# Moving the transpose of the normalised rows to another PSUM bank and to an earlier point in the attention pipeline's steps

A Trainium2 kernel in raw Bass, reviewed for correctness before it was run.

## The reference

~~~python
import numpy as np
import jax
import jax.numpy as jnp
def _softmax(x, axis=-1):
    return jax.nn.softmax(x, axis=axis)
def _gelu(x):
    return jax.nn.gelu(x, approximate=True)
def _silu(x):
    return jax.nn.silu(x)
def _sigmoid(x):
    return jax.nn.sigmoid(x)
def _layernorm(x, axis=-1, eps=1e-05):
    m = jnp.mean(x, axis=axis, keepdims=True)
    v = jnp.var(x, axis=axis, keepdims=True)
    return (x - m) / jnp.sqrt(v + eps)
def _scatter_add(tgt, idx, src, axis=0):
    return tgt.at[idx].add(src)
def _segment_sum(src, seg, n):
    return jax.ops.segment_sum(src, seg, n)
kernel_name = 'mk_flamingo_gated_d1_seqx_r4_f09ae3'
def setup_inputs(seed: int=0):
    np.random.seed(seed)
    _w = jnp.asarray
    def _rec_inputs():
        import jax
        import jax.numpy as jnp
        _rk = jax.random.key(seed)
        x = 7.22e-05 + 1 * jax.random.normal(jax.random.fold_in(_rk, 1), (8, 256, 256), jnp.float32)
        _lenS = 256 - jax.random.randint(jax.random.fold_in(_rk, 7), (8,), 0, max(1, 256 // 4) + 1, jnp.int32)
        _lenS2 = 77 - jax.random.randint(jax.random.fold_in(_rk, 8), (8,), 0, max(1, 77 // 4) + 1, jnp.int32)
        _ctx_1024P = jax.random.normal(jax.random.fold_in(_rk, 11), (8, 16, 256), jnp.float32)
        _ctx_1024c = jax.random.dirichlet(jax.random.fold_in(_rk, 511), 0.3 * jnp.ones((16,), jnp.float32), (8, 77))
        _ctx_1024t = jnp.einsum('bsk,bkd->bsd', _ctx_1024c, _ctx_1024P)
        _ctx_1024t = _ctx_1024t * jax.lax.rsqrt(jnp.mean(jnp.square(_ctx_1024t)) + 1e-12) * 0.953939
        ctx_1024 = 4.13588e-05 + 0.999923 * (_ctx_1024t + 0.3 * jax.random.normal(jax.random.fold_in(_rk, 611), (8, 77, 256), jnp.float32))
        _validS = jnp.arange(256)[None, :] < _lenS[:, None]
        _validS2 = jnp.arange(77)[None, :] < _lenS2[:, None]
        _causal = jnp.tril(jnp.ones((256, 256), dtype=bool))
        mask_BxS2_bf0 = jnp.logical_not(jnp.ones((8, 77), dtype=bool))
        _g = jax.random.normal(jax.random.fold_in(_rk, 9001), (2, 1), jnp.float32)
        _g = jnp.sign(_g) * jnp.maximum(jnp.abs(_g), 1.0) + (_g == 0) * 1.0
        g_xattn = _g[0]
        g_ffn = _g[1]
        return (x, ctx_1024, mask_BxS2_bf0, g_xattn, g_ffn)
    x, ctx_1024, mask_BxS2_bf0, g_xattn, g_ffn = _rec_inputs()
    def _L0_xattn_setup():
        import jax, jax.numpy as jnp
        import numpy as np
        DIM = 256
        N_HEAD = 16
        BS, QLEN, KLEN = (4, 512, 512)
        key = jax.random.key(seed)
        ks = jax.random.split(key, 12)
        s = 1.0 / np.sqrt(DIM)
        inp = {'q_in': jax.random.normal(ks[0], (BS, QLEN, DIM), jnp.float32), 'k_in': jax.random.normal(ks[1], (BS, KLEN, DIM), jnp.float32), 'v_in': jax.random.normal(ks[2], (BS, KLEN, DIM), jnp.float32), 'key_padding_mask': jnp.zeros((BS, KLEN), dtype=bool), 'Wq': jax.random.normal(ks[3], (DIM, DIM), jnp.float32) * s, 'bq': jnp.zeros((DIM,), jnp.float32), 'Wk': jax.random.normal(ks[4], (DIM, DIM), jnp.float32) * s, 'bk': jnp.zeros((DIM,), jnp.float32), 'Wv': jax.random.normal(ks[5], (DIM, DIM), jnp.float32) * s, 'bv': jnp.zeros((DIM,), jnp.float32), 'Wo': jax.random.normal(ks[6], (DIM, DIM), jnp.float32) * s, 'bo': jnp.zeros((DIM,), jnp.float32)}
        return inp
    _L0_xattn_all = _L0_xattn_setup()
    _L0_xattn_in = {k: v for k, v in _L0_xattn_all.items() if k in ('Wq', 'bq', 'Wk', 'bk', 'Wv', 'bv', 'Wo', 'bo')}
    del _L0_xattn_all
    def _L0_ffn_setup():
        import jax, jax.numpy as jnp
        import numpy as np
        TOP_K = 2
        key = jax.random.key(seed)
        ks = jax.random.split(key, 6)
        B, S, H, F, E = (4, 512, 256, 1024, 8)
        x = jax.random.normal(ks[0], (B, S, H), dtype=jnp.float32)
        gate_w = jax.random.normal(ks[1], (E, H), dtype=jnp.float32) * 0.02
        W1 = jax.random.normal(ks[2], (E, H, F), dtype=jnp.float32) * (1.0 / np.sqrt(H))
        b1 = jnp.zeros((E, F), dtype=jnp.float32)
        W2 = jax.random.normal(ks[3], (E, F, H), dtype=jnp.float32) * (1.0 / np.sqrt(F))
        b2 = jnp.zeros((E, H), dtype=jnp.float32)
        sW1 = jax.random.normal(ks[4], (H, F), dtype=jnp.float32) * (1.0 / np.sqrt(H))
        sb1 = jnp.zeros((F,), dtype=jnp.float32)
        sW2 = jax.random.normal(ks[5], (F, H), dtype=jnp.float32) * (1.0 / np.sqrt(F))
        sb2 = jnp.zeros((H,), dtype=jnp.float32)
        return {'x': x, 'gate_w': gate_w, 'W1': W1, 'b1': b1, 'W2': W2, 'b2': b2, 'sW1': sW1, 'sb1': sb1, 'sW2': sW2, 'sb2': sb2}
    _L0_ffn_all = _L0_ffn_setup()
    _L0_ffn_in = {k: v for k, v in _L0_ffn_all.items() if k in ('gate_w', 'W1', 'b1', 'W2', 'b2', 'sW1', 'sb1', 'sW2', 'sb2')}
    del _L0_ffn_all
    return {'x': x, 'ctx_1024': ctx_1024, 'mask_BxS2_bf0': mask_BxS2_bf0, 'g_xattn': g_xattn, 'g_ffn': g_ffn, 'L0_xattn_Wq': _L0_xattn_in['Wq'], 'L0_xattn_bq': _L0_xattn_in['bq'], 'L0_xattn_Wk': _L0_xattn_in['Wk'], 'L0_xattn_bk': _L0_xattn_in['bk'], 'L0_xattn_Wv': _L0_xattn_in['Wv'], 'L0_xattn_bv': _L0_xattn_in['bv'], 'L0_xattn_Wo': _L0_xattn_in['Wo'], 'L0_xattn_bo': _L0_xattn_in['bo'], 'L0_ffn_gate_w': _L0_ffn_in['gate_w'], 'L0_ffn_W1': _L0_ffn_in['W1'], 'L0_ffn_b1': _L0_ffn_in['b1'], 'L0_ffn_W2': _L0_ffn_in['W2'], 'L0_ffn_b2': _L0_ffn_in['b2'], 'L0_ffn_sW1': _L0_ffn_in['sW1'], 'L0_ffn_sb1': _L0_ffn_in['sb1'], 'L0_ffn_sW2': _L0_ffn_in['sW2'], 'L0_ffn_sb2': _L0_ffn_in['sb2']}
def reference(x, ctx_1024, mask_BxS2_bf0, g_xattn, g_ffn, L0_xattn_Wq, L0_xattn_bq, L0_xattn_Wk, L0_xattn_bk, L0_xattn_Wv, L0_xattn_bv, L0_xattn_Wo, L0_xattn_bo, L0_ffn_gate_w, L0_ffn_W1, L0_ffn_b1, L0_ffn_W2, L0_ffn_b2, L0_ffn_sW1, L0_ffn_sb1, L0_ffn_sW2, L0_ffn_sb2):
    import jax
    import jax.numpy as jnp
    def _L0_xattn_ref(q_in, k_in, v_in, key_padding_mask, Wq, bq, Wk, bk, Wv, bv, Wo, bo):
        import jax, jax.numpy as jnp
        import numpy as np
        DIM = 256
        N_HEAD = 16
        BS, QLEN, KLEN = (4, 512, 512)
        bs, q_len, _ = q_in.shape
        k_len = k_in.shape[1]
        h = N_HEAD
        d = DIM // h
        q = (q_in @ Wq + bq).reshape(bs, q_len, h, d).transpose(0, 2, 1, 3)
        k = (k_in @ Wk + bk).reshape(bs, k_len, h, d).transpose(0, 2, 1, 3)
        v = (v_in @ Wv + bv).reshape(bs, k_len, h, d).transpose(0, 2, 1, 3)
        score = jnp.einsum('bhqd,bhkd->bhqk', q, k) / jnp.sqrt(jnp.float32(d))
        mask = key_padding_mask[:, None, None, :]
        score = jnp.where(mask, jnp.float32(-1e+30), score)
        attn = jax.nn.softmax(score, axis=-1)
        out = jnp.einsum('bhqk,bhkd->bhqd', attn, v).transpose(0, 2, 1, 3).reshape(bs, q_len, DIM)
        return out @ Wo + bo
    def _L0_ffn_ref(x, gate_w, W1, b1, W2, b2, sW1, sb1, sW2, sb2):
        import jax, jax.numpy as jnp
        import numpy as np
        TOP_K = 2
        B, S, H = x.shape
        E = gate_w.shape[0]
        x_flat = x.reshape(-1, H)
        logits = x_flat @ gate_w.T
        probs = jax.nn.softmax(logits.astype(jnp.float32), axis=-1)
        top_w, sel = jax.lax.top_k(probs, TOP_K)
        top_w = top_w / jnp.sum(top_w, axis=-1, keepdims=True)
        combine = jnp.sum(jax.nn.one_hot(sel, E, dtype=top_w.dtype) * top_w[..., None], axis=1)
        combine = combine.astype(x.dtype)
        h = jax.nn.gelu(jnp.einsum('th,ehf->tef', x_flat, W1) + b1[None], approximate=False)
        y = jnp.einsum('tef,efh->teh', h, W2) + b2[None]
        out = jnp.einsum('teh,te->th', y, combine)
        sh = jax.nn.gelu(x_flat @ sW1 + sb1, approximate=False)
        out = out + sh @ sW2 + sb2
        return out.reshape(B, S, H)
    x = x + jnp.tanh(g_xattn[0]) * _L0_xattn_ref(_layernorm(x, axis=-1), ctx_1024, ctx_1024, mask_BxS2_bf0, L0_xattn_Wq, L0_xattn_bq, L0_xattn_Wk, L0_xattn_bk, L0_xattn_Wv, L0_xattn_bv, L0_xattn_Wo, L0_xattn_bo)
    x = x + jnp.tanh(g_ffn[0]) * _L0_ffn_ref(_layernorm(x, axis=-1), L0_ffn_gate_w, L0_ffn_W1, L0_ffn_b1, L0_ffn_W2, L0_ffn_b2, L0_ffn_sW1, L0_ffn_sb1, L0_ffn_sW2, L0_ffn_sb2)
    return x
_drawn_inputs = setup_inputs
def setup_inputs(seed=0):
    import zlib
    import numpy as np
    out = dict(_drawn_inputs(seed))
    spreads = {'L0_xattn_bq': (0.0, 0.1),
     'L0_xattn_bk': (0.0, 0.1),
     'L0_xattn_bv': (0.0, 0.1),
     'L0_xattn_bo': (0.0, 0.1),
     'L0_ffn_b1': (0.0, 0.1),
     'L0_ffn_b2': (0.0, 0.1),
     'L0_ffn_sb1': (0.0, 0.1),
     'L0_ffn_sb2': (0.0, 0.1)}
    factors = {}
    for name, (base, spread) in spreads.items():
        noise = np.random.default_rng([zlib.crc32(name.encode()), seed]).standard_normal(out[name].shape)
        drawn = base * np.exp(spread * noise) if base else spread * noise
        out[name] = jnp.asarray(drawn.astype(out[name].dtype))
    for name, factor in factors.items():
        out[name] = (out[name] * factor).astype(out[name].dtype)
    return out
~~~

## The kernel before

This version passed the check below.

Parts that the change does not touch are left out, as marked.

~~~python
from contextlib import ExitStack
import concourse.bass as bass
from concourse import mybir
F32 = mybir.dt.float32
F32R = mybir.dt.float32r
BF16 = mybir.dt.bfloat16
I32 = mybir.dt.int32
U8 = mybir.dt.uint8
ALU = mybir.AluOpType
ACT = mybir.ActivationFunctionType
AX_X = mybir.AxisListType.X
P = 128
EPS = 1e-5
MASKED = -4e30
FAR = 99.0
def each(engine, first, end, body):
    if end - first == 1:
        body(first)
    elif end > first:
        with engine.Fori(first, end) as i:
            body(i)
def in_pairs(engine, first, end, body):
# ... lines 23 to 32 left out
):
    B, SQ, D = x.shape
    SK = ctx.shape[1]
    H = 16
    DH = D // H
    E, _, F = W1.shape
    NT = B * SQ // P
    TB = SQ // P
    C = D // P
    FC = F // P
    HC = H // C
    CTX = B * SK
    SCALE = float(DH) ** -0.5
    HK = H * SK
    CHUNKS, NPAIR = [], 0
# ... lines 48 to 51 left out
    NCH = len(CHUNKS)
    PARTS = ((0, 4), (4, 8), (8, NCH))
    FIRST = 4
    SPREAD = ((0, NCH // 2), (NCH // 2, NCH))
    assert (P, TB, C, HC * DH) == (128, 2, 2, P) and MASKED * SCALE == -1e30
    TOP = 2
    NA = NT // 2 + 1
    NB = NT - NA
    NR = (TOP * NT * P + E * (P - 1)) // P
    TILES = NA + NR + NB
    R0, R1 = NA, NA + NR
    PH = E + 2
    rows = nc.dram_tensor("routed_x", (NR * P, D), F32, kind="Internal").ap()
    routed_y = nc.dram_tensor("routed_y", (NR * P, D), F32, kind="Internal").ap()
# ... lines 66 to 73 left out
    with ExitStack() as stack:
        def sb(name, shape, dt=F32, where=stack):
            return where.enter_context(nc.sbuf_tensor(name, shape, dt))
        def sem(name):
            return stack.enter_context(nc.semaphore(name))
# ... lines 79 to 86 left out
        stage2 = sb("stage2", [P, FC, D])
        ident = sb("ident", [P, P])
        ones = sb("ones", [P, P], BF16)
        before = sb("before", [P, P], BF16)
# ... lines 91 to 121 left out
        NCT = (CTX + P - 1) // P
# ... lines 123 to 141 left out
        nw = a("nw", [P, 3, NT])
        xn = a("xn", [P, D])
        xnT = a("xnT", [P, C, P])
        qTh = a("qTh", [P, C, P], F32R)
        qTl = a("qTl", [P, C, P], F32R)
# ... lines 147 to 165 left out
        TE = [P, NT, E]
# ... lines 167 to 186 left out
        ps = stack.enter_context(nc.psum_tensor("ps", [P, 8, 512], F32))
        HG = (6, 6, 4)
# ... lines 189 to 193 left out
        spread_bank = (6, 7, 3, 4, 6, 7, 6, 6)
        p_in = ps[:, 5, 0:D]
        p_l = ps[:, 5, 0:E]
        p_wo = ps[:, 6, 0:D]
        p_o = ps[:, 7, 0:H * (DH + 1)].rearrange("p (h d) -> p h d", d=DH + 1)
        k_banks, v_banks = (0, 1, 2, 7), (3, 4, 6, 7)
# ... lines 200 to 204 left out
        names = """consts copies_set x_in0 x_in1 ctx_in wk_in wv_in wq_in wo_in bk_in bq_in mask_in gate_w_in bv_in bo_in zero_set rows_zeroed gate_tanh
            ctxT_ps ctxT_sb kT_ps kT_sb kT_lo gates_in v_ps v_sb mask_set gT_ps gT_sb
            ln_stats ln_mv ln_log ln_rstd ln_newton far_set
            kd_ready xn_ready xnT_ps xnT_sb q_ps q_hi q_sb s_ps s_max p_sub p_exp pt_ps pt_sb pv_part v_spread_ps v_spread
            o_sum o_norm oT_ps oT_sb wo_ps x1_mid x1_done st2_done mv2_done ln2_log r2_done
            nw_a nw_b nw_c nw_d x2_ready x2_out x2T_ps x2T_sb l_ps l_sb
            route tiles_set chosen_set rank_ps share_in share_tanh tables_set slots_set scattered
# ... lines 212 to 214 left out
        S = {n: sem(n) for n in names}
# ... lines 216 to 221 left out
        def _(sp):
# ... lines 223 to 235 left out
            def load_rows(i, parity, kind):
                if not isinstance(i, int) or i >= 2:
                    sp.wait_ge(S["xT_ps"], i - 1)
                if kind == "routed":
                    src = rows_v[bass.ds(i - R0, 1)].rearrange("o p d -> (o p) d")
                else:
                    src = x2[:, bass.ds(i if kind == "early" else i - NR, 1), :].rearrange("p o d -> p (o d)")
                sp.dma_start(xrow[:, parity, :], src).then_inc(xrow_in[parity], 16)
            each(sp, 0, NA, keep_x2)
# ... lines 245 to 248 left out
            SHARE = -(-NR // NB)
# ... lines 250 to 268 left out
        def _(pool):
# ... lines 270 to 273 left out
            sW1_v, sW2_v = chunked(sW1), chunked(sW2)
            pool.memset(ident[:], 0.0).then_inc(S["consts"], 1)
            pool.memset(ones[:], 1.0).then_inc(S["consts"], 1)
            pool.memset(before[:], 1.0).then_inc(S["consts"], 1)
# ... lines 278 to 281 left out
            pool.wait_ge(S["consts"], 7)
            pool.affine_select(out=ident[:], in_=ident[:], compare_op=ALU.not_equal, fill=1.0, base=0,
                               pattern=[[-1, P]], channel_multiplier=1).then_inc(S["consts"], 1)
            pool.affine_select(out=before[:], in_=before[:], compare_op=ALU.is_gt, fill=0.0, base=0,
# ... lines 286 to 310 left out
            def key_diag(b):
                pool.wait_ge(S["kT_lo"], C if (b + 1) * SK <= CTX // 2 else 2 * C)
                if b >= 2:
                    pool.wait_ge(S["s_ps"], TB * (b - 1))
# ... lines 315 to 422 left out
            for t in range(NT):
                for k in range(TOP):
# ... lines 425 to 427 left out
                    ).then_inc(g_in[t // 2], 16)
        @block.tensor
        def _(pe):
            mm = nc.tensor.matmul
            pe.wait_ge(S["consts"], 8)
            pe.wait_ge(S["ctx_in"], 32)
            for k in range(NCT):
                n = min(P, CTX - k * P)
                dst = ps[:, k, :]
                for c in range(C):
                    last = nc.tensor.transpose(dst[:, c * P:c * P + n], ctx_r[0:n, k, c * P:(c + 1) * P],
                                               ident[0:n, 0:n])
                last.then_inc(S["ctxT_ps"], 1)
            pe.wait_ge(S["wk_in"], 16)
            pe.wait_ge(S["ctxT_sb"], NCT)
            HALF = CTX // 2
# ... lines 444 to 447 left out
                                  ctxT[:, ci, n * HALF:(n + 1) * HALF], start=ci == 0, stop=ci == C - 1)
                    last.then_inc(S["kT_ps"], 1)
            def values(batches):
                for b in batches:
                    dst = ps[0:SK, v_banks[b // 2], :]
                    for ci in range(C):
                        last = mm(dst[:, (b % 2) * D:(b % 2 + 1) * D], ctxT[:, ci, b * SK:(b + 1) * SK], wv[:, ci, :],
                                  start=ci == 0, stop=ci == C - 1)
                    if b % 2:
                        last.then_inc(S["v_ps"], 1)
            def turn_gate():
                for c in range(C):
                    last = nc.tensor.transpose(ps[:, 7, c * E:(c + 1) * E], gate_r[:, c * P:(c + 1) * P],
                                               ident[0:E, 0:E])
                last.then_inc(S["gT_ps"], 1)
            def turn_rows(i, parity):
                pe.wait_ge(xrow_in[parity], 8 * (i - parity) + 16)
                for c in range(C):
                    last = nc.tensor.transpose(p_x[:, c, :], xrow[:, parity, c * P:(c + 1) * P], ident[:])
                last.then_inc(S["xT_ps"], 1)
            def turn_hidden(i):
                for n in range(2):
                    pe.wait_ge(S["h_act"], 2 * i + n + 1)
                    for c in range(FC // 2):
                        last = nc.tensor.transpose(p_hT[:, n, c, :], hid[:, n, c * P:(c + 1) * P], ident[:])
                    last.then_inc(S["hT_ps"], 1)
            def up(i, p, s):
                pe.wait_ge(S["w1_ready"], p + 1)
                pe.wait_ge(S["xT_lo"], i + 1)
                for n in range(2):
                    if not isinstance(i, int) or i >= 1:
                        pe.wait_ge(S["h_add"], 2 * i - 1 + n)
                    part = lambda w, c: w[:, bass.ds(s, 1), c, n * (F // 2):(n + 1) * (F // 2)].rearrange(
                        "p o f -> p (o f)")
                    for c in range(C):
                        mm(p_h[:, n, :], xTh[:, c, :], part(w1l, c), start=c == 0, stop=False)
                        mm(p_h[:, n, :], xTh[:, c, :], part(w1h, c), start=False, stop=False)
                        last = mm(p_h[:, n, :], xTl[:, c, :], part(w1h, c), start=False, stop=c == C - 1)
                    last.then_inc(S["h_ps"], 1)
            def down(i, p, s):
                pe.wait_ge(S["w2_ready"], p + 1)
                if not isinstance(i, int) or i >= 1:
                    pe.wait_ge(S["y_sum"], i)
                for c in range(FC):
                    if c % (FC // 2) == 0:
                        pe.wait_ge(S["hT_lo"], 2 * i + 1 + c // (FC // 2))
                    part = lambda n: w2hl[:, bass.ds(s, 1), c, 0:n].rearrange("p o f -> p (o f)")
                    mm(p_y, hTh[:, c, :], part(2 * D), start=c == 0, stop=False)
                    last = mm(p_y[:, 0:D], hTl[:, c, :], part(D), start=False, stop=c == FC - 1)
                last.then_inc(S["y_ps"], 1)
            def norm_in(t):
                pe.wait_ge(S["xn_ready"], t + 1)
                for c in range(C):
                    last = nc.tensor.transpose(p_in[:, c * P:(c + 1) * P], xn[:, c * P:(c + 1) * P], ident[:])
                last.then_inc(S["xnT_ps"], 1)
            def queries(t):
                pe.wait_ge(S["xnT_sb"], t + 1)
                for co in range(C):
                    for ci in range(C):
                        last = mm(p_in[:, co * P:(co + 1) * P], wq[:, ci, co * P:(co + 1) * P], xnT[:, ci, :],
                                  start=ci == 0, stop=ci == C - 1)
                last.then_inc(S["q_ps"], 1)
            def scores(t):
                if not isinstance(t, int) or t >= 1:
                    pe.wait_ge(S["p_sub"], t)
                pe.wait_ge(S["q_sb"], t + 1)
                b = t // TB
                pe.wait_ge(S["kd_ready"], 2 * C * (b + 1))
                for c, h0, h1, n, col in score_parts:
                    dst = ps[:, n, col:col + (h1 - h0) * SK]
                    for q, keys in ((qTh, kdl), (qTh, kdh), (qTl, kdh)):
                        mm(dst, q[:, c, :], keys[:, bass.ds(b % 2, 1), c, h0:h1, :].rearrange("p o h k -> p (o h k)"),
                           start=keys is kdl, stop=False)
                    masked = mask_bf[0:1, bass.ds(b * SK, SK)].unsqueeze(1).to_broadcast([1, h1 - h0, SK])
                    last = mm(dst, ones_bf[0:1, :], masked, start=False, stop=True)
                last.then_inc(S["s_ps"], 1)
            def spread(q):
                pair, (j0, j1) = q // 2, SPREAD[q % 2]
                first = CHUNKS[j0][2]
                wide = CHUNKS[j1 - 1][2] + CHUNKS[j1 - 1][1] - CHUNKS[j1 - 1][0] - first
                out_v = ps[:, spread_bank[q], 0:2 * wide * (DH + 1)].rearrange("p (b n d) -> p b n d", b=2, d=DH + 1)
                for j in range(j0, j1):
                    h0, h1, at, n = CHUNKS[j]
                    key0 = j * P % SK
                    last = mm(out_v[0:n, :, at - first:at - first + h1 - h0, :],
                              copies[:].rearrange("k o q -> k (o q)")[:, key0:key0 + n],
                              vals[:, 2 * pair:2 * pair + 2, h0:h1, :], start=True, stop=True)
                last.then_inc(S["v_spread_ps"], 1)
            def turn_probs(t, g):
                if g == 0:
                    pe.wait_ge(S["p_exp"], t + 1)
                    if not isinstance(t, int) or t >= 1:
                        pe.wait_ge(S["pt_sb"], 3 * t)
                if g == 2:
                    pe.wait_ge(S["pt_sb"], 3 * t + 1)
                j0, j1 = PARTS[g]
                for j in range(j0, j1):
                    n = CHUNKS[j][3]
                    last = nc.tensor.transpose(ps[0:n, part_bank[g], (j - j0) * P:(j - j0 + 1) * P],
                                               front[:, j * P:j * P + n], ident[:])
                last.then_inc(S["pt_ps"], 1)
            def attend(t, j0, j1):
                if j0 == 0:
                    if not isinstance(t, int) or t >= 1:
                        pe.wait_ge(S["o_norm"], t)
                    mm(p_o, zeros_bf[:, 0:P], zeros_bf[:].rearrange("o (h d) -> o h d", d=DH + 1),
                       start=True, stop=False)
                g = [n for n, (a0, a1) in enumerate(PARTS) if a0 < j1 <= a1][0]
                pe.wait_ge(S["pt_sb"], 3 * t + g + 1)
                for j in range(j0, j1):
                    h0, h1, at, n = CHUNKS[j]
                    last = mm(p_o[:, h0:h1, :], probT[0:n, j, :],
                              spread_v[0:n, bass.ds(t // TB, 1), at:at + h1 - h0, :].rearrange("k o n d -> k (o n) d"),
                              start=False, stop=j == NCH - 1)
                if j1 == PARTS[g][1]:
                    last.then_inc(S["pv_part"], 1)
            def turn_heads(t):
                pe.wait_ge(S["o_norm"], t + 1)
                if not isinstance(t, int) or t >= 1:
                    pe.wait_ge(S["x1_mid"], t)
                for c in range(C):
                    last = nc.tensor.transpose(p_wo[:, c * P:(c + 1) * P], o_n[:, c * P:(c + 1) * P], ident[:])
                last.then_inc(S["oT_ps"], 1)
            def project(t):
                pe.wait_ge(S["oT_sb"], t + 1)
                for c in range(C):
                    last = mm(p_wo, oT[:, c, :], wo[:, c, :], start=c == 0, stop=c == C - 1)
                last.then_inc(S["wo_ps"], 1)
            def turn_x2(t):
                pe.wait_ge(S["x2_ready"], t + 1)
                for c in range(C):
                    last = nc.tensor.transpose(p_in[:, c * P:(c + 1) * P], x2row[:, c * P:(c + 1) * P], ident[:])
                last.then_inc(S["x2T_ps"], 1)
            def route_logits(t):
                pe.wait_ge(S["x2T_sb"], t + 1)
                for c in range(C):
                    last = mm(p_l, x2T[:, c, :], gateT[:, c, :], start=c == 0, stop=c == C - 1)
                last.then_inc(S["l_ps"], 1)
            def step(t):
                known = isinstance(t, int)
                ok = lambda u: not known or 0 <= u < NT
                if ok(t - 3):
                    pe.wait_ge(S["q_sb"], t + 2 if ok(t + 1) else NT)
                    route_logits(t - 3)
                if known and t == 0:
                    pe.wait_ge(S["v_spread"], 2)
                    spread(4)
                    spread(5)
                if known and t == 1:
                    spread(6)
                if known and t == 2:
                    pe.wait_ge(S["x1_mid"], 1)
                    spread(7)
                if ok(t + 1):
                    scores(t + 1)
                if known and t in (0, 1, 2):
                    pe.wait_ge(S["v_spread"], (6, 7, 8)[t])
                if known and t == NT - 1:
                    pe.wait_ge(S["l_sb"], t - 2)
                    turn_rows(0, 0)
                if ok(t):
                    turn_probs(t, 0)
                    turn_probs(t, 1)
                if ok(t - 1):
                    turn_heads(t - 1)
                if ok(t - 2):
                    if ok(t - 3):
                        pe.wait_ge(S["l_sb"], t - 2)
                    if known and t == NT - 1:
                        pe.wait_ge(S["xT_lo"], 1)
                    turn_x2(t - 2)
                if ok(t):
                    turn_probs(t, 2)
                    attend(t, 0, 4)
                if ok(t + 2):
                    if ok(t - 2):
                        pe.wait_ge(S["x2T_sb"], t - 1)
                    norm_in(t + 2)
                if ok(t):
                    attend(t, 4, 6)
                if ok(t + 2):
                    queries(t + 2)
                if ok(t - 1):
                    project(t - 1)
                if ok(t):
                    attend(t, 6, 8)
                    attend(t, 8, NCH)
                if known and t == NT - 1:
                    up(0, 0, 0)
            pe.wait_ge(S["wv_in"], 16)
            values((0, 1))
            norm_in(0)
            pe.wait_ge(S["wq_in"], 16)
            queries(0)
            pe.wait_ge(S["kT_lo"], 2 * C)
            values(range(2, B))
            pe.wait_ge(S["q_sb"], 1)
            norm_in(1)
            pe.wait_ge(S["mask_set"], 2)
            scores(0)
            queries(1)
            pe.wait_ge(S["gate_w_in"], 16)
            pe.wait_ge(S["v_sb"], B // 2)
            turn_gate()
            pe.wait_ge(S["gT_sb"], 1)
            pe.wait_ge(S["copies_set"], 1)
            for q in range(4):
                spread(q)
            pe.wait_ge(S["wo_in"], 16)
            step(0)
            step(1)
            step(2)
            each(pe, 3, NT - 2, step)
            for t in range(NT - 2, NT + 3):
                step(t)
            def places():
                pe.wait_ge(S["chosen_set"], 1)
                mm(p_place, before[:], chosen[:], start=True, stop=False)
                for u in range(NT):
                    last = mm(p_place[:, u + 1:NT + 1, :], ones[:],
                              chosen[:, u:u + 1, :].to_broadcast([P, NT - u, E]), start=False, stop=u == NT - 1)
                last.then_inc(S["rank_ps"], 1)
            def phase_at(i):
                if isinstance(i, int) and i < R0:
                    return 0, 0
                if isinstance(i, int) and i >= R1:
                    return PH - 1, (PH - 1) % 2
                p = pe.value_load(phase_of[0:1, bass.ds(i, 1)], min_val=0, max_val=PH - 1)
                return p, p % 2
            def tile(i, parity, now=None, last=None, between=None):
                known = isinstance(i, int)
                turn_hidden(i - 1)
                if not known or i < TILES:
                    up(i, *(now or phase_at(i)))
                if between:
                    between()
                if not known or i < TILES - 1:
                    turn_rows(i + 1, 1 - parity)
                down(i - 1, *(last or phase_at(i - 1)))
            pe.wait_ge(S["l_sb"], NT)
            turn_rows(1, 1)
            tile(1, 1, (0, 0), (0, 0), places)
            in_pairs(pe, 2, R0, lambda i, parity: tile(i, parity, (0, 0), (0, 0)))
            pe.wait_ge(S["tables_set"], 2)
            tile(R0, R0 % 2)
            in_pairs(pe, R0 + 1, TILES - 1, tile)
            tile(TILES - 1, (TILES - 1) % 2)
            tile(TILES, TILES % 2)
        @block.scalar
        def _(act):
            act.dma_start(gates[:, 0:1], g_xattn.partition_broadcast(P)).then_inc(S["gates_in"], 16)
            act.dma_start(gates[:, 1:2], g_ffn.partition_broadcast(P)).then_inc(S["gates_in"], 16)
            by_chunk = lambda v: v.rearrange("(c p) -> p c", p=P)
            act.dma_start(bkT[:], by_chunk(bk), allow_slow_non_contiguous=True).then_inc(S["bk_in"], 16)
            act.wait_ge(S["gates_in"], 32)
            act.activation(tgate[:], gates[:], ACT.Tanh).then_inc(S["gate_tanh"], 1)
            act.preload_act_table_set("natural_log_exp_and_others")
            act.dma_start(mask_u8[:], mask.rearrange("b k -> (b k)").unsqueeze(0)).then_inc(S["mask_in"], 16)
            act.dma_start(bqT[:], by_chunk(bq), allow_slow_non_contiguous=True).then_inc(S["bq_in"], 16)
            act.wait_ge(S["bk_in"], 16)
            def keys_hi(m):
                act.wait_ge(S["kT_ps"], m + 1)
                n, co = m // C, m % C
                act.activation(kTh[:, co, n * CTX // 2:(n + 1) * CTX // 2], ps[:, k_banks[m], 0:CTX // 2],
                               ACT.Identity, bias=bkT[:, co:co + 1]).then_inc(S["kT_sb"], 1)
            def deviations(part, t0, t1):
                act.wait_ge(S["ln_mv"], t1)
                act.activation(lnv[:, t0:t1], mv[:, t0:t1, 1], ACT.Ln, bias=eps[:, 0:1]).then_inc(S["ln_log"], 1)
                act.wait_ge(S["ln_log"], part + 1)
                act.activation(rstd[:, t0:t1], lnv[:, t0:t1], ACT.Exp, scale=-0.5).then_inc(S["ln_rstd"], 1)
            def norm_in(t):
                act.wait_ge(S["xnT_ps"], t + 1)
                act.activation(xnT[:].rearrange("p c q -> p (c q)"), p_in, ACT.Copy).then_inc(S["xnT_sb"], 1)
            def queries(t):
                act.wait_ge(S["q_ps"], t + 1)
                if not isinstance(t, int) or t >= 1:
                    act.wait_ge(S["s_ps"], t)
                for c in range(C):
                    last = act.activation(qTh[:, c, :], p_in[:, c * P:(c + 1) * P], ACT.Identity, bias=bqT[:, c:c + 1])
                last.then_inc(S["q_hi"], 1)
            def exponent(t):
                act.wait_ge(S["p_sub"], t + 1)
                act.activation(front[:, 0:H * SK], front[:, 0:H * SK], ACT.Exp, scale=SCALE).then_inc(S["p_exp"], 1)
            def turned_probs(t, g):
                act.wait_ge(S["pt_ps"], 3 * t + g + 1)
                if not isinstance(t, int) or t >= 1:
                    act.wait_ge(S["pv_part"], 3 * t + g - 2)
                j0, j1 = PARTS[g]
                act.activation(probT[:, j0:j1, :], ps[:, part_bank[g], 0:(j1 - j0) * P].rearrange(
                    "p (j q) -> p j q", q=P), ACT.Copy).then_inc(S["pt_sb"], 1)
            def turned_heads(t):
                act.wait_ge(S["oT_ps"], t + 1)
                act.activation(oT[:].rearrange("p c q -> p (c q)"), p_wo, ACT.Copy).then_inc(S["oT_sb"], 1)
            def rows_hi(i):
                act.wait_ge(S["xT_ps"], i + 1)
                act.activation(xTh[:], p_x, ACT.Copy).then_inc(S["xT_hi"], 1)
            def turned_x2(t):
                act.wait_ge(S["x2T_ps"], t + 1)
                if not isinstance(t, int) or t >= 1:
                    act.wait_ge(S["l_ps"], t)
                act.activation(x2T[:].rearrange("p c q -> p (c q)"), p_in, ACT.Copy).then_inc(S["x2T_sb"], 1)
            def deviation(t):
                act.wait_ge(S["mv2_done"], t + 1)
                act.activation(lnv2[:], mv2[:, 1:2], ACT.Ln, bias=eps[:, 0:1]).then_inc(S["ln2_log"], 1)
                act.activation(nw2[:, 0:1], mv2[:, 1:2], ACT.Identity, bias=neg_eps[:, 0:1], scale=-0.5
                               ).then_inc(S["nw_a"], 1)
                act.wait_ge(S["ln2_log"], t + 1)
                act.activation(r2[:], lnv2[:], ACT.Exp, scale=-0.5).then_inc(S["r2_done"], 1)
                act.wait_ge(S["r2_done"], t + 1)
                act.activation(nw2[:, 1:2], r2[:], ACT.Square).then_inc(S["nw_b"], 1)
                act.wait_ge(S["nw_b"], t + 1)
                act.wait_ge(S["nw_a"], t + 1)
                act.activation(nw2[:, 2:3], nw2[:, 1:2], ACT.Identity, scale=nw2[:, 0:1], bias=one_half[:, 0:1]
                               ).then_inc(S["nw_c"], 1)
                act.wait_ge(S["nw_c"], t + 1)
                act.activation(nw2[:, 3:4], nw2[:, 2:3], ACT.Copy, scale=r2[:, 0:1]).then_inc(S["nw_d"], 1)
            def step(t):
                ok = lambda u: not isinstance(t, int) or 0 <= u < NT
                if isinstance(t, int) and t == NT - 1:
                    rows_hi(0)
                if ok(t):
                    turned_probs(t, 0)
                    turned_probs(t, 1)
                if ok(t - 1):
                    turned_heads(t - 1)
                if ok(t - 2):
                    turned_x2(t - 2)
                if ok(t):
                    turned_probs(t, 2)
                if ok(t + 2):
                    norm_in(t + 2)
                    queries(t + 2)
                if ok(t + 1):
                    exponent(t + 1)
                if ok(t - 1):
                    deviation(t - 1)
            for m in range(C):
                keys_hi(m)
            deviations(0, 0, FIRST)
            for m in range(C, 2 * C):
                keys_hi(m)
            norm_in(0)
            act.wait_ge(S["bq_in"], 16)
            queries(0)
            norm_in(1)
            deviations(1, FIRST, NT)
            queries(1)
            exponent(0)
            step(0)
            step(1)
            each(act, 2, NT - 2, step)
            for t in range(NT - 2, NT + 2):
                step(t)
            def hidden_hi(i):
                for n in range(2):
                    act.wait_ge(S["hT_ps"], 2 * i + n + 1)
                    act.activation(hTh[:, n * (FC // 2):(n + 1) * (FC // 2), :], p_hT[:, n, :, :],
                                   ACT.Copy).then_inc(S["hT_hi"], 1)
            def gelu(i):
                for n in range(2):
                    act.wait_ge(S["h_add"], 2 * i + n + 1)
                    act.activation(hid[:, n, :], hid[:, n, :], ACT.Gelu).then_inc(S["h_act"], 1)
            def store_y(i):
                act.wait_ge(S["y_sum"], i + 1)
                act.dma_start(y_v[bass.ds(i - R0, 1)].rearrange("o p d -> (o p) d"), yrow[:]).then_inc(S["y_stored"], 16)
            def tile(i, store=False):
                known = isinstance(i, int)
                if not known or i >= 1:
                    hidden_hi(i - 1)
                if store:
                    store_y(i - 2)
                if not known or i < TILES:
                    gelu(i)
                if not known or i < TILES - 1:
                    rows_hi(i + 1)
            tile(0)
            tile(1)
            act.wait_ge(S["share_in"], 1)
            act.activation(lead[:, 1, :], lead[:, 0, :], ACT.Tanh, scale=0.5).then_inc(S["share_tanh"], 1)
            each(act, 2, R0 + 2, tile)
            each(act, R0 + 2, R1 + 2, lambda i: tile(i, True))
            each(act, R1 + 2, TILES - 1, tile)
            tile(TILES - 1)
            tile(TILES)
        @block.vector
        def _(dve):
# ... lines 834 to 842 left out
            ts(iota_far[:], iota_i[:], -FAR, None, ALU.add).then_inc(S["far_set"], 1)
            dve.tensor_copy(copies[:], ident[0:SK, 0:SK].unsqueeze(1).to_broadcast([SK, 3, SK])
                            ).then_inc(S["copies_set"], 1)
            for k in range(NCT):
# ... lines 847 to 885 left out
            def row(ap, t):
                return ap[:, bass.ds(t, 1), :].rearrange("p o d -> p (o d)")
            def norm_in(t):
                if not isinstance(t, int) or t >= 1:
                    dve.wait_ge(S["xnT_ps"], t)
                ts(xn[:], row(xres, t), row(mv, t)[:, 0:1], col(rstd, t), ALU.subtract, ALU.mult
                   ).then_inc(S["xn_ready"], 1)
            def queries_lo(t):
                dve.wait_ge(S["q_hi"], t + 1)
                for c in range(C):
                    last = stt(qTl[:, c, :], p_in[:, c * P:(c + 1) * P], bqT[:, c:c + 1], qTh[:, c, :].bitcast(F32),
                               ALU.add, ALU.subtract)
                last.then_inc(S["q_sb"], 1)
# ... lines 899 to 919 left out
            def spread_out(q):
# ... lines 921 to 923 left out
                wide = CHUNKS[j1 - 1][2] + CHUNKS[j1 - 1][1] - CHUNKS[j1 - 1][0] - first
                full = wide if CHUNKS[j1 - 1][3] == P else CHUNKS[j1 - 1][2] - first
                src = ps[:, spread_bank[q], 0:2 * wide * (DH + 1)].rearrange("p (b n d) -> p b n d", b=2, d=DH + 1)
                for n, a0, a1 in ((P, 0, full), (CHUNKS[-1][3], full, wide)):
                    if a0 < a1:
                        last = tt(spread_v[0:n, 2 * pair:2 * pair + 2, first + a0:first + a1, :], src[0:n, :, a0:a1, :],
                                  pairmask[0:n, first + a0:first + a1].unsqueeze(1).unsqueeze(3).to_broadcast(
                                      [n, 2, a1 - a0, DH + 1]), ALU.mult)
                last.then_inc(S["v_spread"], 1)
            def residual(t):
                dve.wait_ge(S["wo_ps"], t + 1)
                stt(row(xres, t), p_wo, tgate[:, 0:1], row(xres, t), ALU.mult, ALU.add).then_inc(S["x1_mid"], 1)
                dve.wait_ge(S["x1_mid"], t + 1)
                stt(row(xres, t), bo_bc[:], tgate[:, 0:1], row(xres, t), ALU.mult, ALU.add).then_inc(S["x1_done"], 1)
                met(dve)
# ... lines 939 to 967 left out
            def step(t):
# ... lines 969 to 971 left out
                if ok(t - 3):
                    keep_logits(t - 3)
                if isinstance(t, int) and t == NT - 1:
                    rows_lo(0)
                if isinstance(t, int) and t == NT:
                    add_b1(0, 0)
                for q in {0: (4, 5), 1: (6,), 2: (7,)}.get(t, ()) if isinstance(t, int) else ():
                    spread_out(q)
                if ok(t + 1):
# ... lines 981 to 987 left out
                if ok(t + 3):
                    norm_in(t + 3)
                if ok(t):
                    normalise(t)
# ... lines 992 to 996 left out
            newton(0, 0, FIRST)
            norm_in(0)
            for m in range(C, 2 * C):
                keys_lo(m)
# ... lines 1001 to 1005 left out
            queries_lo(0)
            norm_in(1)
            values(1)
            dve.wait_ge(S["x_in1"], 16)
# ... lines 1010 to 1018 left out
            score_sub(0)
            norm_in(2)
            newton(1, FIRST, NT)
            dve.wait_ge(S["gate_tanh"], 1)
# ... lines 1023 to 1053 left out
            def result(i, s, kind):
# ... lines 1055 to 1057 left out
                if kind == "routed":
                    if not isinstance(i, int) or i > R0:
                        dve.wait_ge(S["y_stored"], 16 * (i - R0))
                if kind == "late" and i == R1:
                    dve.wait_ge(S["y_stored"], 16 * NR)
                tt(yrow[:], p_y[:, D:2 * D], ysum[:], ALU.add).then_inc(S["y_sum"], 1)
                if kind != "routed":
                    t = i if kind == "early" else i - NR
                    dve.wait_ge(S["y_sum"], i + 1)
                    if isinstance(t, int) and t == NT - 1:
                        dve.wait_ge(S["out_ready"], NT)
                    stt(row(xres, t), yrow[:], tgate[:, 1:2], row(xres, t), ALU.mult, ALU.add
                        ).then_inc(S["y_done"], 1)
            def phase_at(i):
                if isinstance(i, int) and i < R0:
                    return 0
                if isinstance(i, int) and i >= R1:
                    return (PH - 1) % 2
                return dve.value_load(phase_of[0:1, bass.ds(i, 1)], min_val=0, max_val=PH - 1) % 2
            def combine(t):
                dve.wait_ge(g_in[t // 2], 16 * 2 * TOP)
                dve.wait_ge(S["y_done"], min(t + 1, NT - 1))
                for k in range(TOP):
                    if k == 1:
                        dve.wait_ge(S["g_mid"], t + 1)
                    stt(xres[:, t, :], gath[:, t, k, :], share[:, k, t:t + 1], xres[:, t, :], ALU.mult, ALU.add
                        ).then_inc(S["g_mid"] if k == 0 else S["out_ready"], 1)
            COMBINED = ((), (0, 1), (2, 3, 4), (5, 6, 7), (8, 9, 10), (11, 12, 13), (14, 15))
            assert len(COMBINED) == NB
            def tile(i, kind, now=None, last=None, combined=(), between=None):
                known = isinstance(i, int)
                hidden_lo(i - 1)
                if not known or i < TILES:
                    add_b1(i, phase_at(i) if now is None else now)
                for t in combined[1:]:
                    combine(t - 1)
                if between:
                    between()
                if not known or i < TILES - 1:
                    rows_lo(i + 1)
                for t in combined[-1:]:
                    combine(t)
                result(i - 1, phase_at(i - 1) if last is None else last, kind)
            def slots():
                dve.wait_ge(S["rank_ps"], 1)
# ... lines 1103 to 1141 left out
_INS = ['x', 'ctx_1024', 'mask_BxS2_bf0', 'g_xattn', 'g_ffn', 'L0_xattn_Wq', 'L0_xattn_bq', 'L0_xattn_Wk',
        'L0_xattn_bk', 'L0_xattn_Wv', 'L0_xattn_bv', 'L0_xattn_Wo', 'L0_xattn_bo', 'L0_ffn_gate_w', 'L0_ffn_W1',
        'L0_ffn_b1', 'L0_ffn_W2', 'L0_ffn_b2', 'L0_ffn_sW1', 'L0_ffn_sb1', 'L0_ffn_sW2', 'L0_ffn_sb2']
def kernel(**inputs):
# ... lines 1146 to 1151 left out
    for name in _INS:
        a = np.ascontiguousarray(inputs[name])
        arrays[f"in_{name}"] = a
        args.append(nc.dram_tensor(f"in_{name}", a.shape, mb.dt.from_np(a.dtype), kind="ExternalInput").ap())
    shape = inputs["x"].shape
    args.append(nc.dram_tensor("out_0", shape, mb.dt.float32, kind="ExternalOutput").ap())
# ... lines 1158 to 1161 left out
~~~

## The change

The transpose of the normalised rows for tile t+2 used to share PSUM bank 5 with the queries, the router logits and the turned x2, so it had to wait until late in each step. The change writes it into `p_wo` (bank 6) instead and issues it right after `scores(t + 1)`. The Scalar engine then copies `xnT` out at the start of its step, and `queries(t + 2)` no longer stalls on a fresh transpose. Waits on `x1_mid`, `v_spread` and `xnT_sb` order the new use of bank 6 against the output projection and the value spreading, and two of the attend pieces, `attend(t, 4, 6)` and `attend(t, 6, 8)`, are merged.

~~~diff
--- before.py
+++ after.py
@@ -497,9 +497,9 @@
                 last.then_inc(S["y_ps"], 1)
             def norm_in(t):
                 pe.wait_ge(S["xn_ready"], t + 1)
                 for c in range(C):
-                    last = nc.tensor.transpose(p_in[:, c * P:(c + 1) * P], xn[:, c * P:(c + 1) * P], ident[:])
+                    last = nc.tensor.transpose(p_wo[:, c * P:(c + 1) * P], xn[:, c * P:(c + 1) * P], ident[:])
                 last.then_inc(S["xnT_ps"], 1)
             def queries(t):
                 pe.wait_ge(S["xnT_sb"], t + 1)
                 for co in range(C):
@@ -599,8 +599,14 @@
                     pe.wait_ge(S["x1_mid"], 1)
                     spread(7)
                 if ok(t + 1):
                     scores(t + 1)
+                if ok(t + 2):
+                    if ok(t - 2):
+                        pe.wait_ge(S["x1_mid"], t - 1)
+                    if known and t in (0, 1, 2):
+                        pe.wait_ge(S["v_spread"], (5, 7, 8)[t])
+                    norm_in(t + 2)
                 if known and t in (0, 1, 2):
                     pe.wait_ge(S["v_spread"], (6, 7, 8)[t])
                 if known and t == NT - 1:
                     pe.wait_ge(S["l_sb"], t - 2)
@@ -608,8 +614,9 @@
                 if ok(t):
                     turn_probs(t, 0)
                     turn_probs(t, 1)
                 if ok(t - 1):
+                    pe.wait_ge(S["xnT_sb"], t + 3 if ok(t + 2) else NT)
                     turn_heads(t - 1)
                 if ok(t - 2):
                     if ok(t - 3):
                         pe.wait_ge(S["l_sb"], t - 2)
@@ -621,17 +628,13 @@
                     attend(t, 0, 4)
                 if ok(t + 2):
                     if ok(t - 2):
                         pe.wait_ge(S["x2T_sb"], t - 1)
-                    norm_in(t + 2)
-                if ok(t):
-                    attend(t, 4, 6)
-                if ok(t + 2):
                     queries(t + 2)
                 if ok(t - 1):
                     project(t - 1)
                 if ok(t):
-                    attend(t, 6, 8)
+                    attend(t, 4, 8)
                     attend(t, 8, NCH)
                 if known and t == NT - 1:
                     up(0, 0, 0)
             pe.wait_ge(S["wv_in"], 16)
@@ -716,9 +719,9 @@
                 act.wait_ge(S["ln_log"], part + 1)
                 act.activation(rstd[:, t0:t1], lnv[:, t0:t1], ACT.Exp, scale=-0.5).then_inc(S["ln_rstd"], 1)
             def norm_in(t):
                 act.wait_ge(S["xnT_ps"], t + 1)
-                act.activation(xnT[:].rearrange("p c q -> p (c q)"), p_in, ACT.Copy).then_inc(S["xnT_sb"], 1)
+                act.activation(xnT[:].rearrange("p c q -> p (c q)"), p_wo, ACT.Copy).then_inc(S["xnT_sb"], 1)
             def queries(t):
                 act.wait_ge(S["q_ps"], t + 1)
                 if not isinstance(t, int) or t >= 1:
                     act.wait_ge(S["s_ps"], t)
@@ -762,8 +765,10 @@
                 act.wait_ge(S["nw_c"], t + 1)
                 act.activation(nw2[:, 3:4], nw2[:, 2:3], ACT.Copy, scale=r2[:, 0:1]).then_inc(S["nw_d"], 1)
             def step(t):
                 ok = lambda u: not isinstance(t, int) or 0 <= u < NT
+                if ok(t + 2):
+                    norm_in(t + 2)
                 if isinstance(t, int) and t == NT - 1:
                     rows_hi(0)
                 if ok(t):
                     turned_probs(t, 0)
@@ -774,9 +779,8 @@
                     turned_x2(t - 2)
                 if ok(t):
                     turned_probs(t, 2)
                 if ok(t + 2):
-                    norm_in(t + 2)
                     queries(t + 2)
                 if ok(t + 1):
                     exponent(t + 1)
                 if ok(t - 1):
~~~

## The check

The check is the build for the chip, then a run in the instruction-level simulator with its race detector on. The run must end, and the outputs must be finite and agree with the reference within bounds. The ways it can end:

A. it passes
B. a data race: two accesses to the same memory (SBUF, PSUM or DRAM) that nothing orders, a PSUM bank conflict among them
C. a semaphore race: a wait that different increments can meet, or an increment or clear that is not ordered with a wait and can change what the wait sees
D. deadlock or hang: instructions wait on each other for ever, whether the build finds the cycle, the simulator stops, or the run times out
E. NaN or inf turns up in an output or on the way
F. wrong values: finite, but they differ from the reference by more than the check allows
G. a read of memory that was never written or still holds another tile's data, or an access out of bounds
H. the build refuses the kernel: no space, an operand or instruction that the hardware rules do not allow, or a check of the builder such as low-precision accumulation
I. the chip stops the program with an error

## The review, before the run

Bank 6 gains a user. It now holds `p_wo` (`turn_heads`, `project`), the normalised transposes, `spread` 0, 4, 6 and 7, and one pair of raw values, since `v_banks = (3, 4, 6, 7)`. Each pairing has to be ordered.

**Steady state, bank 6.**
- `norm_in(t + 2)` overwrites the projection of tile t-2. The wait `x1_mid >= t - 1` means `residual(t-2)` has read it. Safe.
- `turn_heads(t - 1)` overwrites the transpose after `xnT_sb >= t + 3` (NT at the tail). This is the Scalar copy of tile t+2. Safe.
- `project(t - 1)` waits for `oT_sb`. Safe.

**Steps 0 to 2, bank 6.**
- `spread(4)` is evacuated at `v_spread` 5, `spread(6)` at 7 and `spread(7)` at 8. The new waits `(5, 7, 8)[t]` match these counts.
- `spread(6)` follows `queries(2)`, which waited for `xnT_sb >= 3`. `spread(7)` waits for `x1_mid >= 1`. Safe.

**Bank 5.**
- `queries(t + 2)` overwrites the turned x2 after `x2T_sb >= t - 1`. It overwrites the previous queries after the `q_sb >= t + 2` wait in `scores(t + 1)`. Safe.
- `turn_x2` still waits for `l_sb`. Safe.

**SBUF.**
- Scalar writes `xnT` after `xnT_ps >= t + 3`. PE signals that after the matmuls of `queries(t+1)`, which read the old contents.
- Vector rewrites `xn` after `xnT_ps`. Safe.

**Deadlock.**
- Scalar now begins step t with `norm_in(t + 2)`. Before that transpose PE needs only Scalar work of step t-1 (`queries(t+1)`, `turned_x2(t-3)`, `turned_heads(t-2)`).
- It also needs `xn_ready >= t + 3`, which comes from Vector step t-1. No cycle found.

**Attend merge.** `attend(t, 4, 8)` gives g = 1, waits for `pt_sb >= 3t + 2` and increments `pv_part` once. The counts are unchanged.

**Prologue, the least trusted place.** `norm_in` is also called outside `step`, and no wait was added there. PE runs this:

`values(range(2, B))`, `pe.wait_ge(S["q_sb"], 1)`, `norm_in(1)`, `scores(0)`, `queries(1)`, and only later `pe.wait_ge(S["v_sb"], B // 2)`.

`values` puts batches 4 and 5 into `ps[0:SK, 6, :]`, with batch 4 in columns 0:256. `norm_in(1)` now writes `ps[:, 6, 0:256]`, exactly over batch 4's values. Before the change it went to bank 5, and the later `v_sb` wait was early enough.

The only gates on `norm_in(1)` are `q_sb >= 1` and `xn_ready >= 2`. Vector's visible order is `queries_lo(0)`, `norm_in(1)`, `values(1)`. Both gates are therefore met before Vector evacuates even pair 1 in bank 4. Scalar's full program evacuates no values, and GpSimd has no PSUM access, so pair 2 in bank 6 must be read by Vector. The helper runs by pair, so that read almost certainly comes after `values(1)`.

Nothing then orders PE's transpose, or Scalar's copy of it, against Vector's read of bank 6. A wait for `v_sb >= 3` before `norm_in(1)` is missing. The Trainium skill's page "PSUM — Partial Sum Buffer" says two engines on one bank and quadrant at once collide, even at different columns.

`norm_in(0)` is safe. Bank 6 is unused before it, and `queries(0)` waits for `xnT_sb` before the values are written there.

The hidden Vector lines leave two alternatives. If pair 2 is read after `score_sub(0)`, the `s_ps` wait orders the read after the overwrite, and batch 4 gets wrong values. If pair 2 is read before `norm_in(1)`, the code is safe, but the visible order argues against that.

Shapes and dtypes match, since `p_wo` and `p_in` are both `[P, D]` fp32. The numerics are otherwise unchanged.

A 5%, B 77%, C 1%, D 3%, E 1%, F 11%, G 1%, H 1%, I 0%.

Forecast: B

## The result

The version failed with a data race.

~~~text
PsumBankConflict: PSUM bank conflict (core 0): DVE READ(ps) and the earlier PE WRITE(ps) both use PSUM bank 6, partitions 0-31, and nothing orders them: the earlier instruction is PE instruction #42 and engine DVE is only synchronized with PE instructions through #36. Two engines may not access one 2048-byte PSUM bank within the same 32-partition quadrant at the same time, reads included and whether or not their bytes overlap (here partitions 0-127 on PE and 0-76 on DVE): the bank is one single-ported RAM per partition and the hardware does not arbitrate. On trn2 the NEFF runs to completion and NRT reports TRAINIUM_NC_ERROR_TYPE_PSUM_COLLISION (NRT_EXEC_COMPLETED_WITH_ERR, code 1004), a colliding read can return corrupted data and a colliding Activation or DVE write is mostly dropped; measured for every pairing of a PE write, an Activation read or write and a DVE read or write in one block, clean across quadrants and across banks. Order the two with a semaphore wait, or put them on different banks. (neuron-cc's scheduler fences such pairs, in a pass concourse does not run; Tile serializes the accesses to each PSUM bank.)
Prior Instruction I-814 :  PE Matmult out=[dt.float32@ps_set+3200:[[4096, 128], [1, 128]]] in=[dt.float32@ident_set:[[128, 128], [1, 128]], dt.float32@xn_set+128:[[256, 128], [1, 128]]] start_tensor_calc=True stop_tensor_calc=True is_transpose=True tile_size=(128, 128) tile_position=(0, 0)  update:S[xnT_ps]++1
Current Instruction I-2665 : DVE TensorTensor wait:S[v_ps]>=3 out=[dt.float32@x2_set+3008:[[4096, 77], [17, 32], [1, 16]]] in=[dt.float32@ps_set+3072:[[4096, 77], [1, 512]], dt.float32@bv_bc_set:[[256, 77], [0, 2], [1, 256]]] op=AluOpType.add  update:S[v_sb]++1
~~~

## The repair

A later version passed the same check. Against the failing version:

~~~diff
--- before.py
+++ after.py
@@ -489,22 +489,22 @@
                 if not isinstance(i, int) or i >= 1:
                     pe.wait_ge(S["y_sum"], i)
                 for c in range(FC):
                     if c % (FC // 2) == 0:
                         pe.wait_ge(S["hT_lo"], 2 * i + 1 + c // (FC // 2))
                     part = lambda n: w2hl[:, bass.ds(s, 1), c, 0:n].rearrange("p o f -> p (o f)")
                     mm(p_y, hTh[:, c, :], part(2 * D), start=c == 0, stop=False)
                     last = mm(p_y[:, 0:D], hTl[:, c, :], part(D), start=False, stop=c == FC - 1)
                 last.then_inc(S["y_ps"], 1)
-            def norm_in(t):
+            def norm_in(t, bank=p_wo):
                 pe.wait_ge(S["xn_ready"], t + 1)
                 for c in range(C):
-                    last = nc.tensor.transpose(p_wo[:, c * P:(c + 1) * P], xn[:, c * P:(c + 1) * P], ident[:])
+                    last = nc.tensor.transpose(bank[:, c * P:(c + 1) * P], xn[:, c * P:(c + 1) * P], ident[:])
                 last.then_inc(S["xnT_ps"], 1)
             def queries(t):
                 pe.wait_ge(S["xnT_sb"], t + 1)
                 for co in range(C):
                     for ci in range(C):
                         last = mm(p_in[:, co * P:(co + 1) * P], wq[:, ci, co * P:(co + 1) * P], xnT[:, ci, :],
                                   start=ci == 0, stop=ci == C - 1)
                 last.then_inc(S["q_ps"], 1)
             def scores(t):
@@ -633,25 +633,25 @@
                 if ok(t - 1):
                     project(t - 1)
                 if ok(t):
                     attend(t, 4, 8)
                     attend(t, 8, NCH)
                 if known and t == NT - 1:
                     up(0, 0, 0)
             pe.wait_ge(S["wv_in"], 16)
             values((0, 1))
-            norm_in(0)
+            norm_in(0, p_in)
             pe.wait_ge(S["wq_in"], 16)
             queries(0)
             pe.wait_ge(S["kT_lo"], 2 * C)
             values(range(2, B))
             pe.wait_ge(S["q_sb"], 1)
-            norm_in(1)
+            norm_in(1, p_in)
             pe.wait_ge(S["mask_set"], 2)
             scores(0)
             queries(1)
             pe.wait_ge(S["gate_w_in"], 16)
             pe.wait_ge(S["v_sb"], B // 2)
             turn_gate()
             pe.wait_ge(S["gT_sb"], 1)
             pe.wait_ge(S["copies_set"], 1)
             for q in range(4):
@@ -712,21 +712,21 @@
                 act.wait_ge(S["kT_ps"], m + 1)
                 n, co = m // C, m % C
                 act.activation(kTh[:, co, n * CTX // 2:(n + 1) * CTX // 2], ps[:, k_banks[m], 0:CTX // 2],
                                ACT.Identity, bias=bkT[:, co:co + 1]).then_inc(S["kT_sb"], 1)
             def deviations(part, t0, t1):
                 act.wait_ge(S["ln_mv"], t1)
                 act.activation(lnv[:, t0:t1], mv[:, t0:t1, 1], ACT.Ln, bias=eps[:, 0:1]).then_inc(S["ln_log"], 1)
                 act.wait_ge(S["ln_log"], part + 1)
                 act.activation(rstd[:, t0:t1], lnv[:, t0:t1], ACT.Exp, scale=-0.5).then_inc(S["ln_rstd"], 1)
-            def norm_in(t):
+            def norm_in(t, bank=p_wo):
                 act.wait_ge(S["xnT_ps"], t + 1)
-                act.activation(xnT[:].rearrange("p c q -> p (c q)"), p_wo, ACT.Copy).then_inc(S["xnT_sb"], 1)
+                act.activation(xnT[:].rearrange("p c q -> p (c q)"), bank, ACT.Copy).then_inc(S["xnT_sb"], 1)
             def queries(t):
                 act.wait_ge(S["q_ps"], t + 1)
                 if not isinstance(t, int) or t >= 1:
                     act.wait_ge(S["s_ps"], t)
                 for c in range(C):
                     last = act.activation(qTh[:, c, :], p_in[:, c * P:(c + 1) * P], ACT.Identity, bias=bqT[:, c:c + 1])
                 last.then_inc(S["q_hi"], 1)
             def exponent(t):
                 act.wait_ge(S["p_sub"], t + 1)
@@ -784,22 +784,22 @@
                 if ok(t + 1):
                     exponent(t + 1)
                 if ok(t - 1):
                     deviation(t - 1)
             for m in range(C):
                 keys_hi(m)
             deviations(0, 0, FIRST)
             for m in range(C, 2 * C):
                 keys_hi(m)
-            norm_in(0)
+            norm_in(0, p_in)
             act.wait_ge(S["bq_in"], 16)
             queries(0)
-            norm_in(1)
+            norm_in(1, p_in)
             deviations(1, FIRST, NT)
             queries(1)
             exponent(0)
             step(0)
             step(1)
             each(act, 2, NT - 2, step)
             for t in range(NT - 2, NT + 2):
                 step(t)
             def hidden_hi(i):
~~~

## Which parts matter

Each of these was run through the same check:

- only the part of the repair at lines 498 to 501 (from `def norm_in(t):`) of the failing version: failed with a data race, as before
- only the part of the repair at lines 721 to 723 (from `def norm_in(t):`) of the failing version: failed with a data race, as before
- the repair without its part at lines 642 to 642 (from `norm_in(0)`) of the failing version: read memory that it had not written, or went out of bounds ("RuntimeError: Attempt to read data for psum tensor ps (id: 1) accessed memory that's uninitialized")
- the repair without its part at lines 648 to 648 (from `norm_in(1)`) of the failing version: failed with a data race, as before
- the repair without its part at lines 793 to 796 (from `norm_in(0)`) of the failing version: read memory that it had not written, or went out of bounds ("RuntimeError: Attempt to read data for psum tensor ps (id: 1) accessed memory that's uninitialized")

## Why

The fault is in the prologue. The change retargeted the transpose inside the `norm_in` helper of both PE and Scalar. It added waits only inside `step`. The two prologue calls, `norm_in(0)` and `norm_in(1)`, moved to bank 6 as well and gained no wait.

PE runs `values(range(2, B))`, `pe.wait_ge(S["q_sb"], 1)`, `norm_in(1)`. With `v_banks = (3, 4, 6, 7)`, batches 4 and 5 lie in bank 6. The third `v_ps` increment reports them. The transpose writes columns 0:256 of that bank, which hold batch 4. The only waits between those values and the transposes of `norm_in(1)` are `q_sb >= 1` and `xn_ready >= 2`, and neither says that Vector has read the values.

The message fits this exactly.
- The DVE read starts at `ps_set+3072`, which is 6 × 512, and takes 512 columns on 77 partitions. It waits `S[v_ps]>=3`.
- The PE write starts at `ps_set+3200`, the second transpose of a `norm_in`, and it updates `xnT_ps`.

Counting PE matmuls and transposes, with the waits left out, gives 10 context transposes (NCT = 5, C = 2). Four key groups of two matmuls make 18, taking the partly hidden loop from its four `kT_ps` increments. `values((0, 1))` makes 22, `norm_in(0)` 24 and `queries(0)` 28. Batches 2 and 3 make 32, and batches 4 and 5 make 36. Batches 6 and 7 make 40, and `norm_in(1)` makes 42. So #36 is the matmul that raises `v_ps` to 3, and #42 is the last transpose of `norm_in(1)`.

The repair gives both helpers a `bank` argument and sends both prologue transposes back to `p_in` (bank 5). For tile 1, bank 5 holds the queries of tile 0. The existing `q_sb` wait already shows that Scalar and Vector have read them. This cures the fault, because `norm_in(1)` no longer writes bank 6 and so no longer overwrites batch 4's values before Vector has read them.

The runs of parts separate the lines.
- Either helper's new signature alone leaves the race, since the default is still `p_wo`.
- Without the PE change at line 648 the race remains, so that line is needed to remove it.
- Without line 642, or without the Scalar part at 793–796, PE and Scalar disagree on the bank for tile 0. Scalar then reads a bank nobody has written: bank 5 in the first case, bank 6 in the second.

These last two failures show that the two sides must match. They do not show that tile 0 had to move. By the code, tile 0 in bank 6 is ordered: `queries(0)` waits for `xnT_sb` before PE writes batches 4 and 5. Leaving both tile 0 calls on `p_wo` was not run.

The waits inside `step`, the merged `attend(t, 4, 8)` and Scalar's earlier `norm_in(t + 2)` have nothing to do with this failure. The passing version keeps them all.

Another possible repair, `pe.wait_ge(S["v_sb"], 3)` before `norm_in(1)`, was not run. The hidden Vector lines keep its cost and full order out of view.

## On a chip

The fault could do harm on a chip. The Trainium skill's page "PSUM — Partial Sum Buffer" says the hardware does not arbitrate two engines on one bank and quadrant; on a collision the run ends with status 1004 and colliding reads can return wrong data. Even without an exact overlap in time, the code lets the transpose overwrite batch 4's values before Vector reads them, and no error need be raised then.

## The review in hindsight

The review was right in the place, the buffer and the letter. The deciding step was to follow the helper to its callers: "`norm_in` is also called outside `step`, and no wait was added there." It then set the columns of `norm_in(1)` against `v_banks` and asked what each gate proves. It used Vector's visible order to show that `q_sb` and `xn_ready` are both met before `values(1)`.

The position of Vector's read of pair 2 had to be inferred, because its lines are hidden, and the review said so. The message confirms the inference: at that read Vector is synchronised with PE only through #36. It also rules out both alternatives. A read before Vector's `norm_in(1)` would have been ordered through `xn_ready`. A read after `s_ps` would have been synchronised past #42.

The review's finding that `norm_in(0)` is safe in bank 6 fits the code, but no run isolates it. Its suggested `v_sb >= 3` wait was not the repair taken and was not run.

## What to carry to other kernels

When a helper's target bank is changed inside the helper, list every call of it, prologue and tail included. For each call, ask what the new bank holds at that moment and which wait proves that its last reader is done. Here the loop calls were all guarded and the race that the check reported came from a prologue call. When writer and reader helpers share a bank choice, change both sides of each call together: both runs in which the two sides disagreed on tile 0's bank read PSUM that nobody had written.
